# A change to a kernel

A Trainium2 kernel in raw Bass. Each change is traced through the code before it is run; then its result is given, and at the end why.

## The inputs

From the reference program:

~~~python
kernel_name = 'mk_adaln_d2_jaxref_r8_079e14'
~~~

The reference program's inputs, by name, type and shape:

~~~text
L0_attn_x: float32 [16, 512, 128]
L0_attn_A: float32 [128, 16, 16]
L0_attn_Bp: float32 [128, 16]
L0_attn_Cp: float32 [128, 16]
L0_attn_Dp: float32 [128]
L0_attn_Wg: float32 [128, 128]
L0_attn_bg: float32 [128]
L0_attn_gamma: float32 [128]
L0_attn_beta: float32 [128]
L0_ffn_gate_w: float32 [128, 8]
L0_ffn_gate_b: float32 [8]
L0_ffn_expert_w: float32 [8, 128, 128]
L0_ffn_expert_b: float32 [8, 128]
L0_c: float32 [16, 128]
L0_wmod: float32 [128, 768]
L1_attn_Wq: float32 [128, 128]
L1_attn_bq: float32 [128]
L1_attn_Wk: float32 [128, 128]
L1_attn_bk: float32 [128]
L1_attn_Wv: float32 [128, 128]
L1_attn_bv: float32 [128]
L1_attn_Wo: float32 [128, 128]
L1_attn_bo: float32 [128]
L1_ffn_norm_scale: float32 [128]
L1_ffn_gate_w: float32 [128, 8]
L1_ffn_gate_b: float32 [8]
L1_ffn_mlp1_w: float32 [8, 128, 512]
L1_ffn_mlp1_b: float32 [8, 512]
L1_ffn_mlp2_w: float32 [8, 256, 128]
L1_ffn_mlp2_b: float32 [8, 128]
L1_c: float32 [16, 128]
L1_wmod: float32 [128, 768]
~~~

## The kernel

This version passes the check below. Parts that the changes do not touch are left out, as marked.

~~~python
from contextlib import ExitStack
import concourse.bass as bass
from concourse import mybir
from concourse.alu_op_type import AluOpType as ALU
F32 = mybir.dt.float32
BF16 = mybir.dt.bfloat16
I32 = mybir.dt.int32
U32 = mybir.dt.uint32
ACT = mybir.ActivationFunctionType
AX = mybir.AxisListType
P = 128
D = 128
C = 4
N = 16
R = 8
# ... lines 16 to 18 left out
E = 8
I2 = 512
# ... lines 21 to 29 left out
def build(nc, a, out):
    B = a["x"].shape[0]
    NI = B // U
    TILES = B * C
# ... lines 34 to 37 left out
    with ctx:
        def sb(name, shape, dt=F32, scope=ctx):
            names_used.append(name)
            return scope.enter_context(nc.sbuf_tensor(f"{name}_{len(names_used)}", shape, dt))
        phase_sems = []
        passed = nc.alloc_semaphore(name="passed")
        def sem(name):
            phase_sems.append(nc.alloc_semaphore(name=name))
            return phase_sems[-1]
# ... lines 47 to 49 left out
        def wait(eng, semaphore, value):
            eng.wait_ge(semaphore, value)
# ... lines 52 to 56 left out
        ps = ctx.enter_context(nc.psum_tensor("ps", [P, 8, 512], F32))
# ... lines 58 to 65 left out
        xg = sb("xg", [P, D, TILES])
# ... lines 67 to 74 left out
        with ExitStack() as sc:
# ... lines 76 to 79 left out
            GQ = G // FOURS
# ... lines 81 to 161 left out
            with nc.Block() as block:
# ... lines 163 to 213 left out
                def _(dve):
# ... lines 215 to 287 left out
                    for lv in range(LEVELS):
                        m = 1 << lv
                        for q in range(FOURS):
# ... lines 291 to 293 left out
                            gs = slice(GQ * q, GQ * (q + 1))
# ... lines 295 to 337 left out
                def _(act):
# ... lines 339 to 342 left out
                    def modulation():
                        act.wait_ge(s_modT, 1)
                        for j in range(8):
                            last = nc.scalar.activation(mod_t[:, j, :], ps[:, 6, 16 * j:16 * j + B], ACT.Copy,
                                                        bias=float(j in (CA0, CB0, CA1)))
# ... lines 348 to 366 left out
                    for lv in range(LEVELS):
# ... lines 368 to 370 left out
                        for q in range(FOURS):
                            slot = FOURS * lv + q
                            gs = slice(GQ * q, GQ * (q + 1))
# ... lines 374 to 382 left out
                    def modulated(b):
# ... lines 384 to 386 left out
                        nc.scalar.activation(h_t[b % U][:, :], ps[:, TURN + b % 2, :], ACT.Identity,
                                             bias=mod_t[:, SA0, b:b + 1], scale=mod_t[:, CA0, b:b + 1]).then_inc(s_h, 1)
# ... lines 389 to 403 left out
                def _(pe):
# ... lines 405 to 459 left out
                    def final(n):
                        bank = FIN + n % 2
# ... lines 462 to 496 left out
        with ExitStack() as sc:
# ... lines 498 to 529 left out
                def exists(self, v):
                    return not isinstance(self.i, int) or 0 <= self.i * U + v < G
                def done(self, name, v):
                    if self.exists(v):
                        self.eng.wait_ge(s2[name], self.value(U, v + 1))
# ... lines 535 to 541 left out
            with nc.Block() as block:
# ... lines 543 to 553 left out
                def _(act):
                    def body(g, steps):
                        for v in steps:
                            if g.exists(v - 4):
                                g.done("out_ps", v - 4)
                                nc.scalar.activation(g.channels(v - 4), ps[:, 4 + v % U, 0:R * TS].rearrange("p (r t) -> p r t", r=R), ACT.Copy).then_inc(s_yc, 1)
# ... lines 560 to 637 left out
        with ExitStack() as sc:
# ... lines 639 to 646 left out
            which = sb("which", [K3, 2], scope=sc)
# ... lines 648 to 683 left out
            def exists(w):
                return 0 <= w < B
            def done(eng, name, w):
                if exists(w):
                    eng.wait_ge(s[name], w + 1)
# ... lines 689 to 691 left out
            def expert(eng, name, w, e):
                w, e = w + e // E, e % E
                if exists(w):
                    eng.wait_ge(s[name], w * E + e + 1)
            with nc.Block() as block:
                @block.sync
                def _(sp):
# ... lines 699 to 703 left out
                    sp.dma_start(gw0[:, :], a["gw0"]).then_inc(s["weights"], 16)
                    sp.dma_start(gb0[:, 0, :], a["gb0"].partition_broadcast(P)).then_inc(s["weights"], 16)
                    for j in range(3):
                        sp.dma_start(ebf[j * E:(j + 1) * E, :], a["eb0"]).then_inc(s["weights"], 16)
                    sp.dma_start(ew0[:, :, :], a["ew0"]).then_inc(s["weights"], 16)
# ... lines 709 to 785 left out
                def _(act):
# ... lines 787 to 795 left out
                    def norm_y(w):
                        if exists(w):
                            done(act, "y_shift", w)
                            done(act, "joined", w - 2)
                            for c in range(C):
                                t = w * C + c
                                last = nc.scalar.activation(yn[w % 2][:, c, :], features_of(t), ACT.Identity, bias=shift_y[:, t:t + 1],
                                                            scale=rs_y[:, t:t + 1])
                            last.then_inc(s["y_normed"], 1)
                    def norm_x(w):
                        if exists(w):
                            done(act, "x_shift", w)
                            done(act, "turned", w - 2)
                            for c in range(C):
                                t = w * C + c
                                last = nc.scalar.activation(xn[w % 2][:, c, :], x_tok[:, t, :], ACT.Identity, bias=shift_x[:, t:t + 1],
                                                            scale=rs_x[:, t:t + 1])
                            last.then_inc(s["normed"], 1)
                    def feat(w):
                        if exists(w):
                            done(act, "turned", w)
                            expert(act, "masked", w - W, E - 1)
                            nc.scalar.activation(f_t[w % W][:, :], ps[:, TURN, :], ACT.Identity, bias=mod_t[:, SB0, w:w + 1],
                                                 scale=mod_t[:, CB0, w:w + 1]).then_inc(s["feat"], 1)
                    def hot_half(w):
                        if exists(w):
                            done(act, "hot_ps", w)
                            landed(act, s_kept, w - W)
                            nc.scalar.activation(hot_b[w % W][:, :], ps[0:K3, HOT, :], ACT.Copy).then_inc(s["hot_b"], 1)
                    def scaled(w):
                        if exists(w):
                            expert(act, "product", w, E - 1)
                            done(act, "moe_ps", w - 2)
                            nc.scalar.activation(moe_t[w % 2][:, :], ps[:, w % 2, :], ACT.Copy, scale=mod_t[:, GB0, w:w + 1]).then_inc(s["moe_t"], 1)
# ... lines 830 to 850 left out
                def _(dve):
# ... lines 852 to 878 left out
                    def best(w):
                        if exists(w):
                            done(dve, "lg_ps", w)
                            nc.vector.tensor_tensor(logit[:, :, :], ps[:, LOGIT, 0:C * E].rearrange("p (t e) -> p t e", e=E),
                                                    gb0[:, :, :].to_broadcast([P, C, E]), ALU.add).then_inc(s["lg"], 1)
# ... lines 884 to 904 left out
                    def bias_pieces():
                        dve.wait_ge(s["weights"], 6 * 16)
# ... lines 907 to 953 left out
                def _(pe):
# ... lines 955 to 982 left out
                    def bias(w):
# ... lines 984 to 992 left out
                    pe.wait_ge(s["weights"], 6 * 16)
# ... lines 994 to 1004 left out
                    product(6, 6); product(6, 7); bias(7); product(7, 0); turn(10); product(7, 1); logits(9); product(7, 2); product(7, 3)
                    turn_back(6); product(7, 4); product(7, 5); turn_hot(9); product(7, 6); product(7, 7); bias(8); product(8, 0)
                    turn(11); product(8, 1); logits(10); product(8, 2); product(8, 3); turn_back(7); product(8, 4); product(8, 5)
                    turn_hot(10); product(8, 6); product(8, 7); bias(9); product(9, 0); turn(12); product(9, 1); logits(11); product(9, 2)
                    product(9, 3); turn_back(8); product(9, 4); product(9, 5); turn_hot(11); product(9, 6); product(9, 7); bias(10)
                    product(10, 0); turn(13); product(10, 1); logits(12); product(10, 2); product(10, 3); turn_back(9); product(10, 4)
                    product(10, 5); turn_hot(12); product(10, 6); product(10, 7); bias(11); product(11, 0); turn(14); product(11, 1)
                    logits(13); product(11, 2); product(11, 3); turn_back(10); product(11, 4); product(11, 5); turn_hot(13)
                    product(11, 6); product(11, 7); bias(12); logits(14); product(12, 0); product(12, 1); product(12, 2); turn(15)
                    turn_back(11); product(12, 3); turn_hot(14); logits(15); product(12, 4); product(12, 5); product(12, 6)
                    product(12, 7); bias(13); turn_hot(15); product(13, 0); product(13, 1); product(13, 2); product(13, 3); product(13, 4)
                    product(13, 5); product(13, 6); turn_back(12); product(13, 7); bias(14); product(14, 0); product(14, 1)
                    product(14, 2); product(14, 3); product(14, 4); product(14, 5); product(14, 6); product(14, 7); bias(15)
# ... lines 1018 to 1020 left out
        QK = 2 * D
        VE = HD + 1
        PAY = D + 4
        S = 2
        SP = S * P
        CAP = B * C * P + SP
# ... lines 1027 to 1035 stand in the diff
        NP = BT // V
        parts = nc.dram_tensor("parts", [(2 * TILES + S * BT) * P, D], F32).ap()
        number = sb("number", [P, BT])
        cnt = sb("cnt", [P, E])
        cnti = sb("cnti", [P, E], I32)
        nti = sb("nti", [P, E], I32)
        ntile = sb("ntile", [P, E])
        upto = sb("upto_e", [P, E])
        first = sb("first", [P, E])
        step = sb("step", [P, E])
        last_tile = sb("last_tile", [P, 1])
        surplus = sb("surplus", [P, BT])
        beside = sb("beside", [P, BT, S])
        expert = sb("expert", [P, BT])
        row = sb("row", [P, BT])
        meta = sb("meta", [P, BT], I32)
        digits = sb("digits", [P, NP, V])
        packf = sb("packf", [P, NP])
        packs = sb("packs", [P, NP], I32)
        base = sb("base", [P, E])
        far = sb("far", [P, S, PAY])
        with ExitStack() as sc:
# ... lines 1058 to 1064 left out
            ns = sb("ns", [P, 1], scope=sc)
# ... lines 1066 to 1073 left out
            which = sb("which", [3, 2], scope=sc)
# ... lines 1075 to 1087 left out
            qk = [sb(f"qk{j}", [P, 2, C * P], scope=sc) for j in range(2)]
            ex = sb("ex", [P, 2, C * P], scope=sc)
            lg = sb("lg", [P, 2, C * P], scope=sc)
# ... lines 1091 to 1113 left out
            place = sb("place", [P, C], scope=sc)
# ... lines 1115 to 1118 left out
            slot0 = sb("slot0", [P, E], scope=sc)
            rank = sb("rank", [P, C, E], scope=sc)
            sel = sb("sel", [P, 2, C, E], scope=sc)
            pos = sb("pos", [P, 2, C], scope=sc)
            posu = [sb(f"posu{j}", [P, 2, C], U32, scope=sc) for j in range(2)]
            names = ("first", "weights", "slots", "heads", "split", "init", "nrm0", "turned", "feat", "k_ps", "q_ps", "v_ps", "v", "abs_k", "abs_q", "relu_k", "relu_q",
# ... lines 1125 to 1131 stand in the diff
            counts = sb("counts", [P, E], I32, scope=sc)
            ge, gst = (q[:, :, :].rearrange("p e t -> p (e t)")[:, 0:BT * E].rearrange("p (b e) -> p b e", e=E) for q in qc)
            SCATTERS = 2 * C
            NUM = 4
            Q_PS, K_PS, V_PS = 5, 6, 7
            DEN, X_TURN, STATE = 5, 5, 5
            WO, SPREAD, PAY_TURN, RANK = 6, 6, 6, 6
            BACK, K1, LOGIT = 7, 7, 7
            GROUPS = P // (2 * H)
# ... lines 1141 to 1152 stand in the diff
            act_t = [f_t[v][:, :].rearrange("p (f t) -> p f t", f=2) for v in range(2)]
            yw = [(h4 + gx)[v // 2][:, S * (v % 2):S * (v % 2 + 1), :] for v in range(V)]
            own = sb("own", [P, 4, V, S], scope=sc)
            dest = sb("dest", [P, V, S], U32, scope=sc)
            Q = 8
            flat = [q[:, :, :].rearrange("p a b -> p (a b)") for q in qk + [ex, lg, qc[0]]] + [kvb[:, q * HD * D:(q + 1) * HD * D] for q in range(KB)]
            part = [q.rearrange("p (c j d) -> p c j d", c=C, j=2) for q in flat]
            gates = payb[:, 0:B * D].rearrange("p (b d) -> p b d", d=D)
            s_part = [sem(f"p5_part{q}") for q in range(Q)]
            s_gate = sem("p5_gates")
            s_sum = sem("p5_sum")
# ... lines 1164 to 1170 stand in the diff
            s_out = [sem(f"p4_out{v}") for v in range(V)]
            class Tiles:
                def __init__(self, eng, i):
                    self.eng, self.i, self.made = eng, i, {}
                def value(self, per, k):
                    if isinstance(self.i, int):
# ... lines 1177 to 1180 left out
                def exists(self, v):
                    return not isinstance(self.i, int) or 0 <= self.i * V + v < BT
                def done(self, name, v, alone=False):
                    if self.exists(v):
                        (hold if alone else wait)(self.eng, m[name], self.value(V, v + 1))
                def landed(self, sems, v, per=1):
                    if self.exists(v):
                        wait(self.eng, sems[v % V], self.value(16 * per, 16 * per * (v // V) + 16 * per))
                def grouped(self, name, v, per=1, k=1, alone=False):
                    if self.exists(v):
                        (hold if alone else wait)(self.eng, m[name], self.value(per * V // GT, per * (v // GT) + k))
# ... lines 1192 to 1195 left out
                def packed(self, ahead=0):
                    i = self.i + ahead
                    at = slice(i, i + 1) if isinstance(i, int) else bass.ds(i, 1)
                    return self.eng.value_load(packs[0:1, at], min_val=0, max_val=E ** V - 1)
                def expert(self, packed, v):
                    return self.eng.snap((packed >> (3 * v)) & (E - 1), min_val=0, max_val=E - 1)
# ... lines 1202 to 1206 left out
            def need(eng, name, count):
                if count > seen.get((eng, name), 0):
                    eng.wait_ge(s[name], count)
                    seen[eng, name] = count
            def exists(w):
                return 0 <= w < B
# ... lines 1213 to 1222 left out
            with nc.Block() as block:
                @block.sync
                def _(sp):
                    sp.dma_start(bkf[:, :], a["bqkv"][D:QK].partition_broadcast(3)).then_inc(s["first"], 16)
                    sp.dma_start(wqkv[:, :], a["Wqkv_t"]).then_inc(s["first"], 16)
                    sp.dma_start(b2f, a["b2"].rearrange("e d -> (e d)").partition_broadcast(3)).then_inc(m["bias"], 16)
                    with nc.allow_non_contiguous_dma(reason="one number per partition"):
                        sp.dma_start(bq[:, :], a["bqkv"][0:D].rearrange("(p o) -> p o", o=1)).then_inc(s["first"], 16)
# ... lines 1231 to 1233 left out
                        sp.dma_start(ns[:, :], a["ns"].rearrange("(p o) -> p o", o=1)).then_inc(s["weights"], 16)
                    wo_by_slot = a["Wo_t"].rearrange("(h e) d -> h e d", e=HD)
                    for e in range(HD):
                        sp.dma_start(wo[e * H:(e + 1) * H, :], wo_by_slot[:, e, :]).then_inc(s["slots"], 16)
                    sp.wait_ge(s["heads"], 1)
                    sp.dma_start(gw[:, 0:E], a["gw1"]).then_inc(s["weights"], 16)
                    sp.dma_start(gb[:, 0, :], a["gb1"].partition_broadcast(P)).then_inc(s["weights"], 16)
                    def load(w):
                        sp.dma_start(rows[w % W][:, :, :], rows_dram[w:w + 1, 2 * D:5 * D].rearrange("o (j d) -> (o j) d", d=D).partition_broadcast(P)).then_inc(
# ... lines 1243 to 1253 stand in the diff
                        need(sp, "gx", w - W + 1)
                        load(w)
                    for u in range(W):
                        sp.wait_ge(s_rows[u], 16 * (B // W))
                    sp.wait_ge(s["place"], 1)
                    for e in range(E // 2):
# ... lines 1260 to 1283 stand in the diff
                    for b in range(B):
                        if b >= Q:
                            sp.wait_ge(s_total, b - Q + 1)
                        sp.dma_start(part[b % Q][:, :, :, :].rearrange("p c j d -> p (c j d)"), both[:, b, :]).then_inc(s_part[b % Q], 16)
                    for q in range(Q):
# ... lines 1289 to 1347 left out
                def _(act):
# ... lines 1349 to 1351 left out
                    def variance_log(w):
                        if exists(w):
# ... lines 1354 to 1357 left out
                            nc.scalar.activation(rv[w % 2][:, :], mv[w % 2][:, :, 1], ACT.Ln, bias=eps[:, :]).then_inc(s["lv"], 1)
                    def variance_root(w):
                        if exists(w):
                            need(act, "lv", w + 1)
                            nc.scalar.activation(rv[w % 2][:, :], rv[w % 2][:, :], ACT.Exp, scale=-0.5).then_inc(s["rs"], 1)
                    def square_log(w):
                        if exists(w):
                            need(act, "sq", w + 1)
                            need(act, "pay", w - 1)
                            nc.scalar.activation(rm[w % 2][:, :], ms[w % 2][:, :], ACT.Ln, bias=eps[:, :], scale=1.0 / D).then_inc(s["me"], 1)
                    def square_root(w):
                        if exists(w):
                            need(act, "me", w + 1)
                            nc.scalar.activation(rm[w % 2][:, :], rm[w % 2][:, :], ACT.Exp, scale=-0.5).then_inc(s["rm"], 1)
                    def payload(w):
                        if exists(w):
# ... lines 1374 to 1378 left out
                            nc.scalar.activation(pay[w % PB][:, :, D:D + 1], place[:, :].unsqueeze(2), ACT.Copy, bias=float(2 * C * P * w)).then_inc(s["pay"], 1)
# ... lines 1380 to 1385 left out
                    def abs_queries(w):
                        if exists(w):
                            if w == 0:
                                act.wait_ge(s["first"], 3 * 16)
                            need(act, "q_ps", w + 1)
                            need(act, "sub", w)
                            nc.scalar.activation(ex[:, 0, :], ps[:, Q_PS, :], ACT.Abs, bias=bq[:, :]).then_inc(s["abs_q"], 1)
                    def abs_keys(w):
                        if exists(w):
                            need(act, "k_ps", w + 1)
                            need(act, "sub", w)
                            nc.scalar.activation(ex[:, 1, :], ps[:, K_PS, :], ACT.Abs).then_inc(s["abs_k"], 1)
                    def relu_queries(w):
                        if exists(w):
                            if w == 0:
                                act.wait_ge(s["first"], 3 * 16)
# ... lines 1402 to 1404 left out
                            nc.scalar.activation(qk[w % 2][:, 0, :], ps[:, Q_PS, :], ACT.Relu, bias=bq[:, :]).then_inc(s["relu_q"], 1)
                    def relu_keys(w):
                        if exists(w):
# ... lines 1408 to 1411 left out
                            nc.scalar.activation(qk[w % 2][:, 1, :], ps[:, K_PS, :], ACT.Relu).then_inc(s["relu_k"], 1)
                    def values(w):
                        if exists(w):
# ... lines 1415 to 1417 left out
                            nc.scalar.activation(v1[w % 2][:, :, 0:HD, :].rearrange("p c e h -> p c h e"),
                                                 ps[:, V_PS, :].rearrange("p (c h e) -> p c h e", c=C, h=H), ACT.Copy).then_inc(s["v"], 1)
                    def exponentials(w):
                        if exists(w):
                            need(act, "abs_k", w + 1)
                            need(act, "abs_q", w + 1)
                            nc.scalar.activation(ex[:, :, :], ex[:, :, :], ACT.Exp, scale=-1.0).then_inc(s["exp"], 1)
                    def ones_added(w):
                        if exists(w):
                            need(act, "exp", w + 1)
                            need(act, "qk", w)
                            nc.scalar.activation(lg[:, :, :], ex[:, :, :], ACT.Copy, bias=1.0).then_inc(s["u1"], 1)
                    def spread(w):
                        if exists(w):
                            need(act, "spread_ps", w + 1)
                            need(act, "att", w)
                            nc.scalar.activation(rb[:, :], ps[:, SPREAD, :], ACT.Copy).then_inc(s["spread"], 1)
                    def projected(w):
                        if exists(w):
# ... lines 1437 to 1439 left out
                            nc.scalar.activation(wom[:, :], ps[:, WO, :], ACT.Identity, bias=mod_t[:, GA_BO, w:w + 1],
                                                 scale=mod_t[:, GA1, w:w + 1]).then_inc(s["wo_t"], 1)
                    def weigh(w):
                        if exists(w):
# ... lines 1444 to 1448 left out
                            nc.scalar.activation(pay[w % PB][:, :, D + 1:D + 2], idf[:, 1, :].unsqueeze(2), ACT.Copy).then_inc(s["labels"], 1)
                            need(act, "ee", w + 1)
                            nc.scalar.activation(wts[:, 2, :], wts[:, 1, :], ACT.Copy, bias=1.0).then_inc(s["e1"], 1)
                    def logarithm(w):
                        if exists(w):
                            need(act, "cor", w + 1)
                            nc.scalar.activation(lg[:, :, :], lg[:, :, :], ACT.Ln).then_inc(s["ln"], 1)
# ... lines 1456 to 1463 left out
                    def feat(w):
                        if exists(w):
# ... lines 1466 to 1469 left out
                            nc.scalar.activation(f_t[w % 2][:, :], ps[:, X_TURN, :], ACT.Identity, bias=mod_t[:, SA1, w:w + 1],
                                                 scale=mod_t[:, CA1, w:w + 1]).then_inc(s["feat"], 1)
                    def normed(w):
                        if exists(w):
# ... lines 1474 to 1476 left out
                            for c in range(C):
                                last = nc.scalar.activation(h4[w % 2][:, c, :], tile(w, c), ACT.Identity, bias=sh[w % 2][:, c:c + 1], scale=rv[w % 2][:, c:c + 1])
                            last.then_inc(s["normed"], 1)
                    def logits_kept(w):
                        if exists(w):
# ... lines 1482 to 1492 stand in the diff
                            need(act, "lg_ps", w)
                            nc.scalar.activation(p_t[:, :], ps[:, PAY_TURN, :], ACT.Copy).then_inc(s["pay_t"], 1)
                    nc.scalar.preload_act_table_set("natural_log_exp_and_others")
                    for n in range(B + 8):
                        abs_keys(n - 3)
# ... lines 1498 to 1510 left out
                        weigh(n - 8)
                        spread(n - 4)
                        payload(n - 7)
                        turned_pay(n - 7)
                        norm0(n)
# ... lines 1516 to 1530 stand in the diff
                    need(act, "qk", B)
                    def turned(t, v):
# ... lines 1533 to 1561 stand in the diff
                                t.landed(s_out, v - 2 - V, S)
                                t.done("y_ps", v - 2)
                                for c in range(S):
                                    last = nc.scalar.activation(yw[u][:, c, :], ps[:, 6 + v % 2, c * D:(c + 1) * D], ACT.Copy, scale=own[:, 2, u, c:c + 1])
                                last.then_inc(m["yw"], 1)
                    passes(act, body, back=2)
# ... lines 1568 to 1572 left out
                def _(dve):
# ... lines 1574 to 1580 left out
                    nc.vector.memset(far[:, :, :], 0.0).then_inc(s["padrow"], 1)
                    dve.wait_ge(s["init"], 2)
                    dve.wait_ge(s["first"], 3 * 16)
# ... lines 1584 to 1592 left out
                    dve.wait_ge(m["bias"], 16)
                    for j in range(2):
                        nc.vector.tensor_copy(b2h[:, :], b2f[:, :]).then_inc(m["split"], 1)
                        dve.wait_ge(m["split"], 3 * j + 1)
                        nc.vector.tensor_scalar(b2r[:, :], b2h[:, :], which[:, j:j + 1], None, ALU.mult).then_inc(m["split"], 1)
                        dve.wait_ge(m["split"], 3 * j + 2)
                        nc.vector.tensor_tensor(b2f[:, :], b2f[:, :], b2r[:, :], ALU.subtract).then_inc(m["split"], 1)
                        dve.wait_ge(m["split"], 3 * j + 3)
                    nc.vector.tensor_copy(b2x[0:3, :], b2f[:, :]).then_inc(m["split"], 1)
                    dve.wait_ge(s["weights"], 3 * 16)
                    nc.vector.tensor_scalar(gw[:, :], gw[:, :], ns[:, :], None, ALU.mult)
                    dve.wait_ge(s["padrow"], 1)
                    nc.vector.memset(far[:, :, D:D + 1], NOWHERE)
                    nc.vector.memset(far[:, :, D + 1:D + 2], -1.0).then_inc(s["padrow"], 1)
                    for c in range(C):
                        nc.vector.tensor_scalar(place[:, c:c + 1], k("token")[:, 0:1], float(2 * C), float(2 * c), ALU.mult, ALU.add)
                    nc.vector.tensor_copy(earlier[:, :], k("before"))
# ... lines 1610 to 1640 left out
                    def correction(w):
                        if exists(w):
                            need(dve, "u1", w + 1)
                            nc.vector.scalar_tensor_tensor(ex[:, :, :], lg[:, :, :], -1.0, ex[:, :, :], ALU.add, ALU.subtract).then_inc(s["cor"], 1)
                    def corrected(w):
                        if exists(w):
# ... lines 1647 to 1649 left out
                            nc.vector.tensor_tensor(qk[w % 2][:, :, :], qk[w % 2][:, :, :], ex[:, :, :], ALU.subtract).then_inc(s["sub"], 1)
                    def softplus(w):
                        if exists(w):
                            need(dve, "sub", w + 1)
                            need(dve, "ln", w + 1)
                            nc.vector.tensor_tensor(qk[w % 2][:, :, :], qk[w % 2][:, :, :], lg[:, :, :], ALU.add).then_inc(s["qk"], 1)
                    def first_cum(w):
                        if exists(w):
                            need(dve, "k1", w + 1)
                            need(dve, "den", w)
                            nc.vector.tensor_tensor(qd[:, :], ps[:, K1, :], qk[w % 2][:, 0, :], ALU.mult).then_inc(s["qd"], 1)
                    def states(w):
                        if exists(w):
# ... lines 1663 to 1667 left out
                            nc.vector.tensor_tensor(skv[w % 2][:, :, :, :], state_ps(), mask, ALU.mult).then_inc(s["ds"], 1)
# ... lines 1669 to 1711 left out
                    def logits(w):
                        if exists(w):
                            need(dve, "lg_back", w + 1)
                            need(dve, "idx", w)
                            nc.vector.tensor_tensor(logit[:, :, :], ps[:, LOGIT, 0:P].rearrange("p (t e) -> p t e", t=C)[:, :, 0:E],
                                                    gb[:, :, :].to_broadcast([P, C, E]), ALU.add).then_inc(s["lg"], 1)
# ... lines 1718 to 1749 left out
                    def ranked(w):
                        if exists(w):
                            need(dve, "rank_ps", w + 1)
                            need(dve, "sel", w)
                            nc.vector.tensor_tensor(rank[:, :, :], ps[:, RANK, 0:C * E].rearrange("p (e t) -> p t e", e=E),
                                                    slot0[:, :].unsqueeze(1).to_broadcast([P, C, E]), ALU.add).then_inc(s["rank"], 1)
                    def placed(w):
                        if exists(w):
                            need(dve, "rank", w + 1)
                            need(dve, "pos", w)
                            nc.vector.tensor_tensor(sel[:, :, :, :], hot[:, :, :, :], rank[:, :, :].unsqueeze(1).to_broadcast([P, 2, C, E]), ALU.mult).then_inc(s["sel"], 1)
# ... lines 1761 to 1763 left out
                            need(dve, "sel", w + 1)
                            need(dve, "posu", w)
                            nc.vector.tensor_reduce(pos[:, :, :], sel[:, :, :, :], AX.X, ALU.add).then_inc(s["pos"], 1)
                            need(dve, "p1", w + 1)
                            nc.vector.scalar_tensor_tensor(to[:, :, D + 3], wts[:, 1, :], -1.0, to[:, :, D + 2], ALU.add, ALU.mult).then_inc(s["extra"], 1)
                            need(dve, "pos", w + 1)
                            if w >= 2:
# ... lines 1771 to 1779 stand in the diff
                        dve.wait_ge(s["beside"], 2)
                        nc.vector.tensor_scalar(beside[:, :, 0], beside[:, :, 0], k("token")[:, 0:1], None, ALU.add).then_inc(s["beside"], 1)
                    for n in range(B + 5):
                        weighted(n - 1, 0)
                        denominators(n - 1)
# ... lines 1785 to 1809 left out
                    nc.vector.tensor_tensor(base[:, :], ps[:, RANK, 0:E], slot0[:, :], ALU.add).then_inc(s["base"], 1)
                    need(dve, "base", 1)
                    nc.vector.tensor_copy(counts[:, :], base[:, :]).then_inc(s["place"], 1)
                    n = [0]
                    def link(ins):
                        n[0] += 1
                        ins.then_inc(s["plan"], 1)
                        dve.wait_ge(s["plan"], n[0])
# ... lines 1818 to 1841 left out
                    nc.vector.tensor_copy(meta[:, :], row[:, :]).then_inc(s["place"], 1)
                    dve.wait_ge(s["plan"], n[0])
# ... lines 1844 to 1848 left out
                    def weights_and_places(t, v):
                        gs_, tiles = slice(v, v + GT), t.at(v, GT)
                        for u in range(v, v + GT):
                            t.landed(s_in, u)
                            t.landed(s_out, u - V, S)
                        of_tile = expert[:, tiles].unsqueeze(2).to_broadcast([P, GT, S])
# ... lines 1855 to 1860 left out
                        t.done("yw", v + GT - 1 - V)
# ... lines 1862 to 1865 left out
                        nc.vector.tensor_tensor(own[:, 1, gs_, :], own[:, 1, gs_, :], beside[:, tiles, :], ALU.min).then_inc(m["own"], 1)
                        t.grouped("own", v, 4, 4)
                        nc.vector.tensor_copy(dest[:, gs_, :], own[:, 1, gs_, :]).then_inc(m["dest"], 1)
                    def product(t, v):
                        if t.exists(v):
                            t.done("y_ps", v - 2)
# ... lines 1872 to 1892 stand in the diff
                    passes(dve, body)
                    def summed(b):
                        dve.wait_ge(s_part[b % Q], 16 * (b // Q + 1))
                        nc.vector.tensor_tensor(part[b % Q][:, :, 0, :], part[b % Q][:, :, 0, :], part[b % Q][:, :, 1, :], ALU.add).then_inc(s_sum, 1)
                    def scaled(b):
# ... lines 1898 to 1904 left out
                    for b in range(B):
                        summed(b)
                        scaled(b)
                        total(b)
                @block.tensor
                def _(pe):
                    issued = dict.fromkeys(("turned", "queries", "states", "denominators", "keys", "spread", "projected", "turn_pay", "ranks", "values", "first_cum", "back", "logits", "logits_back"), 0)
                    def keys(w):
                        if exists(w):
                            if w == 0:
                                pe.wait_ge(s["first"], 3 * 16)
# ... lines 1916 to 1930 left out
                    def queries(w):
                        if exists(w):
                            if w == 0:
                                pe.wait_ge(s["first"], 3 * 16)
# ... lines 1935 to 1942 left out
                    def values(w):
                        if exists(w):
                            if w == 0:
                                pe.wait_ge(s["first"], 3 * 16)
# ... lines 1947 to 2073 left out
                    def states(w):
                        if exists(w):
                            if w == 0:
                                pe.wait_ge(s["weights"], 3 * 16)
# ... lines 2078 to 2093 left out
                    def ranks(w):
                        if exists(w):
# ... lines 2096 to 2107 left out
                            nc.tensor.matmul(to, one[:, :], upto_now[w % 2][:, :, 0:C], start=False, stop=True).then_inc(s["rank_ps"], 1)
                    def logits(w):
                        if exists(w):
                            if w == 0:
                                pe.wait_ge(s["weights"], 3 * 16)
# ... lines 2113 to 2158 left out
                    need(pe, "rank", B)
                    nc.tensor.matmul(ps[:, RANK, 0:E], one[:, :], upto_now[(B - 1) % 2][:, :, C], start=True, stop=True).then_inc(s["totals"], 1)
                    pe.wait_ge(s["place"], 2)
# ... lines 2162 to 2164 left out
                    need(pe, "base", 1)
                    def turn(t, v):
                        if t.exists(v):
                            t.done("x_t", v - 2)
                            t.landed(s_in, v)
                            for c in range(S):
                                last = nc.tensor.transpose(ps[:, v % 2, c * P:(c + 1) * P], xt[:, v % V, c, 0:D], ident)
                            last.then_inc(m["x_ps"], 1)
                    def body(t, steps):
                        packed = before = None
                        for v in steps:
                            if v == 0 and isinstance(t.i, int) and t.i == 0:
                                turn(t, 0)
                            turn(t, v + 1)
# ... lines 2179 to 2189 stand in the diff
                            if v == 1 and t.exists(0):
                                packed = t.packed()
                            if t.exists(v - 2):
                                e = t.expert(packed, v - 2) if v >= 2 else t.expert(before, v - 2 + V)
                                if isinstance(t.i, int) and t.i == 0 and v == 2:
                                    pe.wait_ge(m["weights"], 16)
# ... lines 2196 to 2198 left out
                                nc.tensor.matmul(ps[:, 6 + v % 2, 0:S * D].rearrange("p (c d) -> p c d", c=S), one[:, :],
                                                 b2x[:, bass.ds(e * D, D)].unsqueeze(1).to_broadcast([P, S, D]), start=True, stop=False)
                                for c in range(S):
                                    to = ps[:, 6 + v % 2, c * D:(c + 1) * D]
                                    for j in range(2):
                                        last = nc.tensor.matmul(to, act_t[v % 2][:, j, c * P:(c + 1) * P], w2[:, bass.ds(e * (2 * D) + j * D, D)],
# ... lines 2205 to 2213 left out
        before=q[:, None] < q[None],
# ... lines 2215 to 2223 left out
def layouts(i):
# ... lines 2225 to 2228 left out
    w1, b1 = i["L1_ffn_mlp1_w"], i["L1_ffn_mlp1_b"]
    tiles = i["L0_attn_x"].shape[0] * C
    return dict(
# ... lines 2232 to 2242 left out
        ns=i["L1_ffn_norm_scale"], gw1=i["L1_ffn_gate_w"], gb1=i["L1_ffn_gate_b"],
        w1=np.concatenate([w1[:, :, 0::2], w1[:, :, 1::2]], 2).transpose(1, 0, 2),
        b1=np.concatenate([b1[:, 0::2], b1[:, 1::2]], 1),
# ... lines 2246 to 2260 left out
~~~

## The check

Each version is built for the chip and then run in the instruction-level simulator with its race detector on. The run must end, and the outputs must be finite and agree with the reference within bounds. A version can fail by a data race, a semaphore race, a deadlock, NaN or inf, wrong values, a read of memory that it has not written, or a refusal by the build. The simulator fills memory that was never written with NaN and refuses most reads of bytes that still belong to an earlier tile. The race detector takes semaphore waits and drains, with what follows from them, as order. Queue order serves between TensorE's matmuls and transposes, except in the row-tile case below; on another engine it does not order a compute instruction's write after an earlier compute instruction's read, whatever the distance. It also counts as data races, when nothing orders them, two engines on one PSUM bank and 32-partition quadrant, reads included; two matmuls from different row tiles of one tiling mode into one bank and quadrant; and two Pool instructions in which different Q7 cores both read or both write the same 16 partitions, the cores being counted from each operand's start partition. A wait on an engine's compute instruction covers its earlier compute instructions. Most reads of SBUF or PSUM bytes last written under another tensor's name are refused, padding included.

## Change 1, to the kernel above

~~~diff
--- before.py
+++ after.py
@@ -1027,9 +1027,7 @@
         rows_of = nc.dram_tensor("rows_of", [E * CAP, PAY], F32).ap()
         I1 = I2 // 2
         NF = I2 // P
-        WB = I2 + NF
-        room = xg[:, :, :].rearrange("p d t -> p (d t)") if D * TILES >= E * WB + 2 * E * D else sb("room", [P, E * WB + 2 * E * D])
-        w1b1 = room[:, 0:E * WB]
+        room = xg[:, :, :].rearrange("p d t -> p (d t)")
         V = 8
         GT = 4
         BT = -(-(2 * TILES // S + E - 1) // V) * V
@@ -1125,7 +1123,7 @@
                      "exp", "u1", "cor", "sub", "ln", "qk", "kv", "tri", "qc", "red", "k1", "qd", "st_ps", "ds", "skv", "den", "rden", "spread_ps", "spread",
                      "att", "fold_ps", "fold", "folded", "wo", "wo_t", "wo_ps", "x3", "st", "mv", "lv", "rs", "sh", "me", "rm", "normed", "cb", "h4", "sq",
                      "pay", "pay_ps", "pay_t", "gx", "x4", "lg_ps", "lg_t", "lg_back", "lg", "max", "idx", "idf", "hot", "ed", "ee", "e1", "p1", "taken", "counted", "carried",
-                     "rank_ps", "rank", "sel", "pos", "posu", "extra", "labels", "totals", "base", "place", "pads", "experts", "plan", "padrow", "beside", "scaled")
+                     "rank_ps", "rank", "sel", "pos", "posu", "extra", "labels", "totals", "base", "place", "pads", "experts", "plan", "padrow", "beside")
             s = {nm: sem(f"p3_{nm}") for nm in names}
             s_rows = [sem(f"p3_rows{u}") for u in range(W)]
             s_scat = [sem(f"p3_scattered{j}") for j in range(PB)]
@@ -1141,12 +1139,16 @@
             DP = 2 * H * (C - 1)
             w2 = sb("w2", [P, E * 2 * D], scope=sc)
             b2x = sb("b2x", [P, E * D], BF16, scope=sc)
-            b2f, b2r = (room[0:3, E * WB + q * E * D:E * WB + (q + 1) * E * D] for q in range(2))
+            b2f, b2r = (room[0:3, q * E * D:(q + 1) * E * D] for q in range(2))
             b2h = sb("b2h", [3, E * D], BF16, scope=sc)
             LAG = 3
             xt = kvb[:, 0:V * S * PAY].rearrange("p (v c d) -> p v c d", v=V, c=S)
             x_t = [qd[:, v * SP:(v + 1) * SP] for v in range(2)]
-            w1c = [q[:, :, :].rearrange("p j t -> p (j t)")[:, 0:WB] for q in (ex, lg)]
+            WC = 4
+            w1c = [(ex, lg)[j // 2][:, j % 2, :] for j in range(WC)]
+            b1 = sb("b1", [P, E * NF], scope=sc)
+            limit = sb("limit", [P, 1], scope=sc)
+            s_w1 = [sem(f"p4_weights{j}") for j in range(WC)]
             glu = [qk[0][:, v, :].rearrange("p (f t) -> p f t", f=2) for v in range(2)]
             lin = [qk[1][:, v, :].rearrange("p (f t) -> p f t", f=2) for v in range(2)]
             gs = [nrm0[v][:, :, :].rearrange("p c d -> p (c d)").rearrange("p (f t) -> p f t", f=2) for v in range(2)]
@@ -1164,7 +1166,7 @@
             s_scaled = sem("p5_scaled")
             s_total = sem("p5_total")
             s_done = sem("p5_out")
-            moe_names = ("weights", "x_ps", "x_t", "w1c", "h_ps", "glu", "lin", "gs", "a",
+            moe_names = ("weights", "x_ps", "x_t", "hg_ps", "h_ps", "glu", "lin", "gs", "a",
                      "y_ps", "yw", "second", "own", "dest", "split", "bias")
             m = {nm: sem(f"p4_{nm}") for nm in moe_names}
             s_in = [sem(f"p4_rows{v}") for v in range(V)]
@@ -1243,11 +1245,9 @@
                             s_rows[w % W], 16)
                     for w in range(W):
                         load(w)
-                    by_expert = w1b1.rearrange("p (e i) -> p e i", i=WB)
-                    sp.dma_start(by_expert[:, :, 0:I2], a["w1"]).then_inc(s["experts"], 16)
                     with nc.allow_non_contiguous_dma(reason="biases by feature"):
                         for f in range(NF):
-                            sp.dma_start(by_expert[:, :, I2 + f], a["b1"][:, f * P:(f + 1) * P].rearrange("e p -> p e")).then_inc(s["experts"], 16)
+                            sp.dma_start(b1[:, :].rearrange("p (e f) -> p e f", f=NF)[:, :, f], a["b1"][:, f * P:(f + 1) * P].rearrange("e p -> p e")).then_inc(s["experts"], 16)
                     sp.dma_start(number[:, :], a["numbers"][0:BT].partition_broadcast(P)).then_inc(s["experts"], 16)
                     sp.dma_start(w2[:, :], a["w2"].rearrange("p e k d -> p (e k d)")).then_inc(m["weights"], 16)
                     for w in range(W, B):
@@ -1260,24 +1260,33 @@
                         row = sp.value_load(counts[0:1, e:e + 1], min_val=e * CAP, max_val=(e + 1) * CAP - SP)
                         sp.dma_start(rows_of[bass.ds(row, SP), :].rearrange("(p c) d -> p c d", c=S), far[:, :, :]).then_inc(s["pads"], 16)
                     sp.wait_ge(s["pads"], 16 * E)
-                    sp.wait_ge(s["experts"], (2 + NF) * 16)
+                    sp.wait_ge(s["experts"], (1 + NF) * 16)
                     for j in range(PB):
                         sp.wait_ge(s_scat[j], 16 * SCATTERS * (B // PB))
                     sp.wait_ge(s["place"], 2)
                     need(sp, "tri", B * C)
                     need(sp, "pay_ps", B)
+                    need(sp, "sub", B)
+                    need(sp, "ln", B)
+                    need(sp, "qk", B)
                     def body(t, steps):
+                        packed = t.packed() if t.exists(0) else None
                         for v in steps:
                             at = t.row(v)
                             t.done("x_ps", v - V, alone=True)
                             t.grouped("dest", v - V, alone=True)
                             sp.dma_start(xt[:, v, :, :], rows_of[bass.ds(at, SP), :].rearrange("(p c) d -> p c d", c=S)).then_inc(s_in[v], 16)
+                            e = t.expert(packed, v)
+                            t.done("h_ps", v - WC)
+                            sp.dma_start(w1c[v % WC], a["w1"][:, bass.ds(e, 1), :].rearrange("p e i -> p (e i)")).then_inc(s_w1[v % WC], 16)
                         if isinstance(t.i, int) and t.i == 0:
                             sp.dma_start(gates[:, :, :], rows_dram[:, 4 * D:5 * D].partition_broadcast(P)).then_inc(s_gate, 16)
                     passes(sp, body)
                     sp.wait_ge(m["weights"], 16)
                     for v in range(V):
                         sp.wait_ge(s_in[v], 16 * NP)
+                    for j in range(WC):
+                        sp.wait_ge(s_w1[j], 16 * (BT // WC))
                     for v in range(V):
                         sp.wait_ge(s_out[v], 16 * S * NP)
                     both = parts[0:2 * TILES * P, :].rearrange("(b p c j) d -> p b (c j d)", p=P, c=C, j=2)
@@ -1482,11 +1491,6 @@
                             need(act, "lg_ps", w + 1)
                             need(act, "lg_back", w)
                             nc.scalar.activation(lg_t[:, :], ps[:, LOGIT, 0:P], ACT.Copy).then_inc(s["lg_t"], 1)
-                    def scaled_weights(q):
-                        need(act, "experts", (2 + NF) * 16)
-                        act.wait_ge(s["weights"], 3 * 16)
-                        by_e = w1b1.rearrange("p (e i) -> p e i", i=WB)[:, 2 * q:2 * q + 2, 0:I2]
-                        nc.scalar.activation(by_e, by_e, ACT.Copy, scale=ns[:, :]).then_inc(s["scaled"], 1)
                     def turned_pay(w):
                         if exists(w):
                             need(act, "pay_ps", w + 1)
@@ -1516,15 +1520,13 @@
                         abs_queries(n - 2)
                         normed(n - 6)
                         relu_queries(n - 2)
-                        if 5 <= n - 2 <= 8:
-                            scaled_weights(n - 2 - 5)
                     act.wait_ge(s["place"], 1)
                     act.wait_ge(s["padrow"], 2)
                     for e in range(E // 2, E):
                         row = act.value_load(counts[0:1, e:e + 1], min_val=e * CAP, max_val=(e + 1) * CAP - SP)
                         act.dma_start(rows_of[bass.ds(row, SP), :].rearrange("(p c) d -> p c d", c=S), far[:, :, :]).then_inc(s["pads"], 16)
                     act.wait_ge(s["place"], 2)
-                    need(act, "scaled", E // 2)
+                    act.wait_ge(s["weights"], 3 * 16)
                     need(act, "den", B)
                     need(act, "turned", B)
                     need(act, "x4", B)
@@ -1533,29 +1535,27 @@
                         if t.exists(v):
                             t.done("h_ps", v - 2)
                             t.done("x_ps", v)
-                            nc.scalar.activation(x_t[v % 2][:, :], ps[:, v % 2, 0:SP], ACT.Copy).then_inc(m["x_t"], 1)
-                    def own_weights(t, packed, v):
-                        if t.exists(v):
-                            e = t.expert(packed, v % V)
-                            t.done("h_ps", v - 2)
-                            t.done("lin", v - 2)
-                            nc.scalar.activation(w1c[v % 2][:, :], w1b1[:, bass.ds(e * WB, WB)], ACT.Copy).then_inc(m["w1c"], 1)
+                            nc.scalar.activation(x_t[v % 2][:, :], ps[:, v % 2, 0:SP], ACT.Copy, scale=ns[:, :]).then_inc(m["x_t"], 1)
+                    ahead = [act.value_load(packs[0:1, 0:1], min_val=0, max_val=E ** V - 1)]
                     def body(t, steps):
-                        first = isinstance(t.i, int) and t.i == 0
-                        packed = t.packed() if t.exists(0) else None
-                        following = None
+                        packed = ahead.pop() if ahead else None
                         for v in steps:
-                            if v == 0 and first:
-                                own_weights(t, packed, 0)
+                            if v == 0 and isinstance(t.i, int) and t.i == 0:
                                 turned(t, 0)
                             turned(t, v + 1)
-                            own_weights(t, packed if v + 1 < V else following, v + 1)
                             if t.exists(v):
+                                e = t.expert(packed, v)
+                                bank = 2 + 2 * (v % 2)
+                                t.done("hg_ps", v)
+                                for f in range(2):
+                                    last = nc.scalar.activation(glu[v % 2][:, f, :], ps[:, bank, f * SP:(f + 1) * SP], ACT.Relu,
+                                                                bias=b1[:, bass.ds(e * NF + f, 1)], scale=-1.0)
+                                last.then_inc(m["glu"], 1)
                                 t.done("a", v - 2)
                                 t.done("glu", v)
-                                nc.scalar.activation(gs[v % 2][:, :, :], glu[v % 2][:, :, :], ACT.Gelu_apprx_sigmoid).then_inc(m["gs"], 1)
+                                nc.scalar.activation(gs[v % 2][:, :, :], glu[v % 2][:, :, :], ACT.Gelu_apprx_sigmoid, bias=limit[:, :], scale=-1.0).then_inc(m["gs"], 1)
                             if v == V - 3 and t.exists(V):
-                                following = t.packed(1)
+                                ahead.append(t.packed(1))
                             if t.exists(v - 2):
                                 u = (v - 2) % V
                                 t.grouped("dest", v - 2)
@@ -1771,9 +1771,12 @@
                                 dve.wait_ge(s_scat[(w - 2) % PB], 16 * SCATTERS * ((w - 2) // PB + 1))
                             nc.vector.tensor_copy(posu[w % 2][:, :, :], pos[:, :, :]).then_inc(s["posu"], 1)
                     def numbers():
-                        dve.wait_ge(s["experts"], (2 + NF) * 16)
-                        lin_bias = w1b1.rearrange("p (e i) -> p e i", i=WB)[:, :, I2 + NF // 2:WB]
+                        dve.wait_ge(s["experts"], (1 + NF) * 16)
+                        lin_bias = b1[:, :].rearrange("p (e f) -> p e f", f=NF)[:, :, NF // 2:NF]
                         nc.vector.tensor_scalar(lin_bias, lin_bias, 1.0, None, ALU.add)
+                        glu_bias = b1[:, :].rearrange("p (e f) -> p e f", f=NF)[:, :, 0:NF // 2]
+                        nc.vector.tensor_scalar(glu_bias, glu_bias, -1.0, 7.0, ALU.mult, ALU.add)
+                        nc.vector.memset(limit[:, :], 7.0)
                         nc.vector.tensor_scalar(beside[:, :, 0], number[:, :], float(SP), float(2 * TILES * P), ALU.mult, ALU.add).then_inc(s["beside"], 1)
                         dve.wait_ge(s["beside"], 1)
                         nc.vector.tensor_scalar(beside[:, :, 1], beside[:, :, 0], k("token")[:, 1:2], None, ALU.add).then_inc(s["beside"], 1)
@@ -1872,21 +1875,21 @@
                             t.done("lin", v)
                             t.done("gs", v)
                             nc.vector.scalar_tensor_tensor(act_t[v % 2][:, :, :], lin[v % 2][:, :, :], -6.0, gs[v % 2][:, :, :], ALU.max, ALU.mult).then_inc(m["a"], 1)
+                    ahead = [dve.value_load(packs[0:1, 0:1], min_val=0, max_val=E ** V - 1)]
                     def body(t, steps):
+                        packed = ahead.pop() if ahead else None
                         for v in steps:
                             if t.exists(v):
+                                e = t.expert(packed, v)
                                 bank = 2 + 2 * (v % 2)
-                                t.done("gs", v - 2)
                                 t.done("h_ps", v)
-                                for f in range(2):
-                                    last = nc.vector.tensor_scalar(glu[v % 2][:, f, :], ps[:, bank, f * SP:(f + 1) * SP], w1c[v % 2][:, I2 + f:I2 + f + 1], 7.0,
-                                                                   ALU.add, ALU.min)
-                                last.then_inc(m["glu"], 1)
                                 t.done("a", v - 2)
                                 for f in range(2):
-                                    last = nc.vector.tensor_scalar(lin[v % 2][:, f, :], ps[:, bank + 1, f * SP:(f + 1) * SP], w1c[v % 2][:, I2 + 2 + f:I2 + 3 + f], 8.0,
-                                                                   ALU.add, ALU.min)
+                                    last = nc.vector.tensor_scalar(lin[v % 2][:, f, :], ps[:, bank + 1, f * SP:(f + 1) * SP],
+                                                                   b1[:, bass.ds(e * NF + 2 + f, 1)], 8.0, ALU.add, ALU.min)
                                 last.then_inc(m["lin"], 1)
+                            if v == V - 3 and t.exists(V):
+                                ahead.append(t.packed(1))
                             product(t, v)
                             if t.exists(v) and v % GT == 0:
                                 weights_and_places(t, v)
@@ -2179,11 +2182,15 @@
                             if t.exists(v):
                                 bank = 2 + 2 * (v % 2)
                                 t.done("x_t", v)
-                                t.done("w1c", v)
+                                if t.exists(v):
+                                    wait(pe, s_w1[v % WC], 16 * ((t.i * V + v) // WC + 1))
                                 t.done("lin", v - 2)
+                                t.done("glu", v - 2)
                                 for f in range(NF):
-                                    last = nc.tensor.matmul(ps[:, bank + f // 2, (f % 2) * SP:(f % 2 + 1) * SP], w1c[v % 2][:, f * P:(f + 1) * P], x_t[v % 2][:, :],
+                                    last = nc.tensor.matmul(ps[:, bank + f // 2, (f % 2) * SP:(f % 2 + 1) * SP], w1c[v % WC][:, f * P:(f + 1) * P], x_t[v % 2][:, :],
                                                             start=True, stop=True)
+                                    if f == 1:
+                                        last.then_inc(m["hg_ps"], 1)
                                 last.then_inc(m["h_ps"], 1)
                             if v == 0 and t.exists(-1):
                                 before = t.packed(-1)
~~~

### Trace

1. Diff in order.
- `room` is always an `xg` view; `w1b1` and `WB` go.
- Semaphore name "scaled" goes.
- `b2f`/`b2r` move to `room` columns 0..2047. `w1c` becomes four 512-column halves of `ex` and `lg`. `b1` [P, 32], `limit` [P, 1] and `s_w1` (4) are new.
- "w1c" becomes "hg_ps".
- SP: the w1 preload goes, b1 loads land in `b1`, "experts" counts 1 + NF, and w1 is fetched per tile.
- ACT: `scaled_weights` and `own_weights` go, `x_t` takes `scale=ns`, and ACT forms glu by Relu from PSUM banks 2 and 4.
- DVE: `numbers` prepares both biases and `limit`; only lin is formed there, with a register-held bias offset.
- PE: waits on `s_w1` and glu, and increments `hg_ps` at f == 1.

2. Room. With B = 16, TILES = 64, so `xg` has 8192 columns; the old conditional needed 8*516 + 2048 = 6176 and already took the view. `b2f` is columns 0..1023 and `b2r` 1024..2047, disjoint. Both are written under `xg`'s name before they are read (`dve.wait_ge(m["bias"], 16)`). Growth is 33 columns, 132 bytes a partition.

3. Counts. "experts" now gets NF = 4 bias DMAs plus `number`: 5*16, which equals `(1 + NF) * 16` on SP and DVE. "weights" gets ns, gw, gb: 3*16, as ACT waits. BT = ceil(71/8)*8 = 72 and NP = 9; each `s_w1[j]` gets 18 DMAs, 288, equal to `16 * (BT // WC)`.

4. Algebra. Old glu was min(h+b, 7). New glu is relu(-h + (7-b)) = 7 - min(h+b, 7), provided `glu_bias` holds 7-b: `-1.0, 7.0, ALU.mult, ALU.add` gives that. Gelu then takes `bias=limit` (7) and `scale=-1.0`, giving the old argument. Lin keeps b+1 and min 8. Scaling row d of w1 by ns[d] equals scaling row d of `x_t`, because d is the contraction partition in both. The values agree up to rounding.

5. Is `b1` ready for ACT and DVE? `numbers` writes columns 2,3 and 0,1 of each expert, disjoint, then `limit`, then "beside" with an increment; `dve.wait_ge(s["beside"], 1)` covers all three on DVE. ACT waits `s["place"]` at 2, whose second increment is DVE's later `meta` copy. The call of `numbers` is in left-out lines, likely before that copy. `ns` lands before ACT's `act.wait_ge(s["weights"], 3 * 16)`.

6. First overwrite of `ex`/`lg` by SP's DMA. The last uses are the subtraction reading `ex` ("sub"), Ln writing `lg` ("ln") and softplus reading `lg` ("qk"). SP has `need` on all three for B. The w1 source slice is [P, 1, 512] flattened to 512, matching the half.

7. Steady reuse of `w1c`. Tile 0: slot 0, no wait. Tile 4: slot 0, `t.done("h_ps", v - WC)` waits h_ps >= 1, after tile 0's matmuls. Tile 71: slot 3, after h_ps 68. PE waits 16*(0//4+1) = 16, then 32 for tile 4, then 288 for tile 71. Only one DMA per semaphore is in flight, because h_ps of v-4 follows PE's wait for that slot's previous load. No partial count can stand in for another.

8. Does the extra SP wait close a cycle? DVE at v = 4 waits for `s_in` of tiles 4..7; row load 7 follows SP's wait for h_ps of tile 2, and DVE has already waited for h_ps of tile 4. At v = 8, `s_in[3]` for tile 11 needs h_ps of tile 6, also past. PE at v turns v+1, whose row load needs only h_ps of v-4 from the extra SP wait. No cycle.

9. `glu` on ACT: write after read. Tile 2 overwrites `glu[0]`, read by ACT's Gelu of tile 0, and ACT's queue does not order that; the new code has no `gs` wait before the write. ACT at tile 1 does execute `t.done("glu", v)`, whose increment comes from ACT's Relu of tile 1, issued after the Gelu of tile 0. That wait covers the Gelu, and tile 2's Relu comes later. The same holds at tile 40 (through 39) and at 71 (through 70). Within a tile, that wait also closes Relu to Gelu.

10. First ACT write into `qk[0]`. DVE's earlier readers are covered by place 2; PE's by `hg_ps` of tile 0, a later PE instruction.

11. PSUM. Tile 0: PE writes bank 2 (f = 0, 1), increments `hg_ps`, then bank 3. ACT reads bank 2 meanwhile, a different bank; DVE reads bank 3 after `h_ps`. Tile 2 returns to both after waits for lin and glu of tile 0. Both matmuls in one bank use start; the Trainium skill's PSUM page says this clears bits, not data, and nothing accumulates there. No collision.

12. `x_t`, `gs`, `lin`. `x_t[(v+1)%2]` waits h_ps of v-1; `gs` and `lin` wait "a" of v-2. DVE no longer needs `gs` before glu, since it does not write glu. ACT at v waits x_ps v+1 and hg_ps v; PE's h at v waits x_t v and glu v-2, both from earlier ACT steps. It proceeds.

13. Operands. `e * NF + 2 + f` reaches 7*4+3 = 31, inside `b1`. ACT and DVE now take a [P, 1] pointer scalar at a register offset, and the Trainium skill does not say whether that is refused. Relu is filler in every table set, so Gelu's set is undisturbed.

14. Carried expert word. `ahead` holds the `packs` value for the next pass, loaded at v = 5. With integer passes, pass 0 pops column 0, loads column 1, pass 1 pops that, and pass 8 loads none because 72 is out. If `passes` kept a hardware loop, a body traced once would keep reading the pre-loop register and biases would go wrong. The body of `passes` is left out. `(t.i * V + v) // WC` on PE is also plain integer arithmetic, which suits unrolled passes. No printed line establishes a loop.

15. Weighing. Counts, banks, lifetimes and algebra close. The riskiest new access is ACT's rewrite of `glu[v % 2]`, closed by `t.done("glu", v)` of the preceding tile. What remains is unseen: a hardware loop in `passes` (wrong values) or refusal of a register-offset scalar. The forecast is that the version should pass.

Verdict before the run: it passes the check (chance of passing: 68 in 100).

### Result

The version failed with a data race.

~~~text
RaceCondition: Single-core race (core 0)
READ(packs_136) without proper synchronization with prior op WRITE(packs_136) which is DVE instruction #1589, but this READ is only synchronized with DVE instructions through #1588.
Prior Instruction I-13762 : DVE TensorCopy wait:S[p3_plan]>=14 out=[dt.int32@packs_136_set:[[9, 128], [1, 9]]] in=[dt.float32@packf_135_set:[[9, 128], [1, 9]]] 
Current Instruction I-13769 : DVE TensorLoad wait:S[p3_q_ps]>=16 out=[R[DVE_tmp_load_packs_136_13768]] in=[dt.int32@packs_136_set:[[9, 1], [1, 1]]] 
~~~

## Trying a fix

The READ is DVE's TensorLoad I-13769, with a q_ps>=16 wait; the WRITE is DVE TensorCopy #1589, from `packf` to `packs`, with a plan>=14 wait. The load's knowledge of DVE ends at #1588. The change set this off with `ahead = [dve.value_load(packs[0:1, 0:1], ...)]`: DVE read no expert word before, and queue order does not make the copy visible. `dve.wait_ge(s["plan"], n[0])` reaches only linked instructions. The copy likely stands unlinked just before the `meta` copy, whose increment takes "place" to 2. ACT reads `packs` after `act.wait_ge(s["place"], 2)`. DVE needs that wait before its first load; the later `t.packed(1)` loads follow it. ACT's preload already has it, so one line mends both DVE places.

~~~diff
--- before.py
+++ after.py
@@ -1876,4 +1876,5 @@
                             t.done("gs", v)
                             nc.vector.scalar_tensor_tensor(act_t[v % 2][:, :, :], lin[v % 2][:, :, :], -6.0, gs[v % 2][:, :, :], ALU.max, ALU.mult).then_inc(m["a"], 1)
+                    dve.wait_ge(s["place"], 2)
                     ahead = [dve.value_load(packs[0:1, 0:1], min_val=0, max_val=E ** V - 1)]
                     def body(t, steps):
~~~

The `counts` copy gives "place" 1 and the `meta` copy gives 2, both from DVE before this wait, so it cannot block. Waiting on the `meta` copy covers #1589 if that copy stands earlier, as ACT's passing use of the same count suggests. No semaphore or memory is added. The remaining risk is a second fault behind the first, in the per-tile weight loads, the `b1` scalars or the move of glu to ACT, which this run may not have reached. Chance of passing: 82 in 100.

The patched version passed the check.

The run confirms that waiting for "place" at 2 orders the copy into `packs` before DVE's loads, and that no second fault lay behind it; the patched version was not run on a chip. The pass shows that this copy stands before the `meta` copy; that it stands just before it is the try's guess at left-out lines. The try's sentence that the `plan` wait reaches only linked instructions is too narrow: a wait also covers the engine's instructions before the last linked one, so it misses only those after it, as the message's cover through #1588 agrees. The patch cures the fault: the wait stands once, before the passes, on DVE's own earlier work, and no part of the change is given up.

## Why change 1 failed

The rule is the check's, and the message applies it: a read after a write on the same DVE queue needs a wait that covers the write, or an explicit drain between them. Before the change no printed DVE line loaded `packs`, and the engines whose loads are printed waited for "place" at 2 first. The added wait is a real cure, since the load cannot run until the writer's completion is signalled.

On a chip harm is likely, not run. The VectorE page says the DRAIN does not make a same-engine read-after-write safe, and the PSUM page says the sequencer waits only for dispatch of earlier engine instructions. A stale word could select wrong experts' `lin` biases for the first eight tiles, and a stale bit pattern could lie outside the declared bounds.

The trace in hindsight. The forecast was wrong. Step 14 met the load and asked only about columns and the loop form: "`ahead` holds the `packs` value for the next pass". It never asked who writes `packs` or what DVE waits for. Step 1 does not list DVE's new load, and step 15 names only a hardware loop and a refused scalar as what remains, so its list of risks was incomplete; its words that lifetimes close and that ACT's rewrite of `glu[v % 2]` is the riskiest new access were wrong, since DVE's unordered load of `packs` was the fault. Step 5 used `s["place"]` at 2 for ACT, and step 10 leaned on it for DVE's earlier work; neither asked whether DVE waits for it.

The printed code showed the contrast: ACT has `act.wait_ge(s["place"], 2)` and PE `pe.wait_ge(s["place"], 2)` before loading `packs`, and SP has `sp.wait_ge(s["place"], 2)` before its new load. DVE, which issues the `meta` copy with that increment, has only a `plan` wait after it in the printed lines.

Step 5 also credits `dve.wait_ge(s["beside"], 1)` with ordering the bias writes on DVE, which holds. Step 13 left the register-offset scalar open; the patched version passed with it.

To carry over. When an engine gains a `value_load` of a buffer that it computes itself, look for order between the last write and the load: a wait, ahead of the load on that engine, for the increment of the writer or of a later compute instruction of the writer's engine, or for something that itself follows such a wait, or an explicit drain of that engine between the write and the load. A wait on another engine does not serve it unless the loading engine then waits for what follows.
